# A change to a kernel

A Trainium2 kernel in raw Bass. Each change is traced through the code before it is run; then its result is given, and at the end why.

## The inputs

The reference program's inputs, by name, type and shape:

~~~text
x: float32 [16, 128, 256]
ctx_512: float32 [16, 128, 64]
L0_attn_w_qkv: float32 [768, 256]
L0_attn_wo: float32 [256, 256]
L0_attn_lambda_q1: float32 [16]
L0_attn_lambda_q2: float32 [16]
L0_attn_lambda_k1: float32 [16]
L0_attn_lambda_k2: float32 [16]
L0_attn_gamma: float32 [256]
L0_attn_beta: float32 [256]
L0_ffn_w_router: float32 [8, 256]
L0_ffn_wg: float32 [8, 640, 256]
L0_ffn_wu: float32 [8, 640, 256]
L0_ffn_wd: float32 [8, 256, 640]
L0_ffn_sg: float32 [2, 640, 256]
L0_ffn_su: float32 [2, 640, 256]
L0_ffn_sd: float32 [2, 256, 640]
~~~

## The kernel

This version passes the check below. Parts that the changes do not touch are left out, as marked.

~~~python
from contextlib import ExitStack
import concourse.bass as bass
from concourse import mybir
F32 = mybir.dt.float32
F16 = mybir.dt.float16
ALU = mybir.AluOpType
ACT = mybir.ActivationFunctionType
AX = mybir.AxisListType
P = 128
B, S, E = 16, 128, 256
T = B * S
EC = E // P
HEADS = 16
KV, GRP = 8, 4
SUB, SD = 32, 8
# ... lines 16 to 20 left out
WSCALE = 256.0
INIT_LAMBDA = 0.8
LN_EPS = 1e-5
NE, NSH, TOPK, I = 8, 2, 2, 640
NX = NE + NSH
IC = I // P
PW = EC * I
HALVES = ((0, 3), (3, 5))
G = 4
NG, GT = B // G, G * P
STEPS = NSH * IC
# ... lines 32 to 36 left out
RINGS = (
# ... lines 38 to 45 left out
    (1, (("apv0", 2, 0), ("abk0", 2, 0), ("cpv0", 4, 0), ("cbk0", 4, 0))),
# ... lines 47 to 52 stand in the diff
    def __init__(self, sem, n, b, k=0):
        self.sem, self.n, self.b, self.k = sem, n, b, k
# ... lines 55 to 60 left out
class Turns:
    def __init__(self, rings, readers):
        self.readers, self.at, self.last = readers, {}, {}
# ... lines 64 to 70 left out
    def wait(self, pe, name, b, f=0):
        key = self.last[name, b, f]
        if key:
            sem, per = self.readers[key[0]]
            pe.wait_ge(sem, per * key[1] + (key[2] + 1 if per == FILLS else per))
class Attention:
    pass
def build(nc, a, out):
    ctx = ExitStack()
    sems = ExitStack()
    with sems, ctx:
        def sb(name, shape, dt=F32):
            return ctx.enter_context(nc.sbuf_tensor(name, shape, dt))
        def sem(name):
            return sems.enter_context(nc.semaphore(name))
        x_row = sb("x_row", [P, B, RW])
        x_all = x_row[:, :, 0:E]
        wst = sb("wst", [P, 2, PW])
        wsh = sb("wsh", [P, NSH, 3, 2, PW], F16)
        xin = sb("xin", [P, XR, RW])
        lg = sb("lg", [P, B, NE])
        id16, id32 = sb("id16", [P, P], F16), sb("id32", [P, P])
# ... lines 93 to 98 stand in the diff
        wq_hi, wq_lo = sb("wq_hi", [P, EC, 3 * E], F16), sb("wq_lo", [P, EC, 3 * E], F16)
        wo_hi, wo_lo = sb("wo_hi", [P, EC, E], F16), sb("wo_lo", [P, EC, E], F16)
        wr_hi, wr_lo = sb("wr_hi", [P, EC, NE], F16), sb("wr_lo", [P, EC, NE], F16)
        wr_st = sb("wr_st", [P, EC, NE])
# ... lines 103 to 108 left out
        def attention_tiles(p, vheads):
# ... lines 110 to 118 left out
            t.ve, t.rstd, t.pad = sb(p + "ve", [P, 1]), sb(p + "rstd", [P, 1]), sb(p + "pad", [P, 1])
# ... lines 120 to 127 left out
            t.s_bn, t.s_mv = sem(p + "bn"), sem(p + "mv")
            t.s_var, t.s_rstd_ok = sem(p + "var"), sem(p + "rstd_ok")
            return t
        x1_ready, x2_ready = sem("x1_ready"), sem("x2_ready")
        A = attention_tiles("a_", HEADS)
        C = attention_tiles("c_", KV)
        a_one, c_one, a_out = ps[:, 4, :], ps[:, 5, :], ps[:, 7, :]
# ... lines 135 to 141 left out
        A.x2t_hi, A.x2t_lo = sb("a_x2t_hi", [P, EC, P], F16), sb("a_x2t_lo", [P, EC, P], F16)
        A.s_xT, A.s_xhi, A.s_xlo, A.s_qk, A.s_vp = (sem("a_" + n) for n in ("xT", "xhi", "xlo", "qk", "vp"))
        A.s_rdve, A.s_rope = sem("a_rdve"), sem("a_rope")
        A.s_ge, A.s_gavg, A.s_g2, A.s_gp, A.s_gs = (sem("a_" + n) for n in ("ge", "gavg", "g2", "gp", "gs"))
# ... lines 146 to 151 stand in the diff
        s_set, s_pset = sem("s_set"), sem("s_pset")
        s_lam, s_lam_exp = sem("s_lam"), sem("s_lam_exp")
        s_x, s_ctx = [sem(f"s_x{k}") for k in range(3)], sem("s_ctx")
        N_CONST = 9
        flat = wst[:].rearrange("p k n -> p (k n)")
# ... lines 157 to 160 left out
        s_xwhi, s_xwlo = sem("s_xwhi"), sem("s_xwlo")
        xs = nc.dram_tensor("xs", (ROWS, RW), F32, kind="Internal").ap()
        acc = nc.dram_tensor("acc", (P + T, E), F32, kind="Internal").ap()
        def load_piece(sp, row, k):
            sp.dma_start(wst[:, k % 2, :], a["wx"][bass.ds(row, 1)].rearrange("o p n -> (o p) n")
                         ).then_inc(s_wst[k % 2], 16)
        def split_high(act, m, k, dst, half=None):
            if half != 1:
                act.wait_ge(s_wst[k % 2], 16 * (m + k // 2) + 16)
            c = slice(0, PW) if half is None else slice(half * PW // 2, (half + 1) * PW // 2)
            ins = act.activation(dst[:, c], wst[:, k % 2, c], ACT.Copy, scale=WSCALE)
            if half != 0:
                ins.then_inc(s_xwhi, 1)
        def split_low(dve, m, k, dst, hi, half=None):
            if half != 1:
                dve.wait_ge(s_xwhi, m + 1)
            c = slice(0, PW) if half is None else slice(half * PW // 2, (half + 1) * PW // 2)
            ins = dve.scalar_tensor_tensor(out=dst[:, c], in0=wst[:, k % 2, c], scalar=WSCALE, in1=hi[:, c],
                                           op0=ALU.mult, op1=ALU.subtract)
            if half != 0:
# ... lines 181 to 186 stand in the diff
            "aqT": (A.s_qm_in, 1), "akT": (A.s_kt_in, 1), "are": (A.s_reqt, 1),
# ... lines 188 to 197 left out
        def _(sp):
            xv = a["x"].rearrange("(b p) c -> p b c", p=P)
            sp.dma_start(x_all[:, 0:1, :], xv[:, 0:1, :]).then_inc(s_x[0], 16)
            sp.dma_start(id32[:], a["id32"]).then_inc(s_id, 16)
            sp.dma_start(wq_st, a["wqkvT"].rearrange("(c p) n -> p c n", p=P)).then_inc(s_wq, 16)
            for dst, src in ((id16, "id16"), (cos, "cos"), (sin, "sin"), (mask4, "mask4"),
                             (grp8, "grp8"), (gam, "gamma"), (bet, "beta")):
                sp.dma_start(dst[:], a[src]).then_inc(s_const, 16)
            sp.dma_start(lam_in[:], a["lams"].rearrange("p (k n) -> p k n", k=4)).then_inc(s_const, 16)
            sp.dma_start(mhalf[:], a["mhalf"]).then_inc(s_const, 16)
            sp.dma_start(x_all[:, 1:4, :], xv[:, 1:4, :]).then_inc(s_x[1], 16)
            sp.dma_start(wo_st, a["woT"].rearrange("(c p) n -> p c n", p=P)).then_inc(s_w, 16)
# ... lines 210 to 342 left out
        def _(act):
# ... lines 344 to 402 left out
            def exp(t, b, f):
                act.wait_ge(t.s_expfill, FILLS * b + f + 1)
                act.activation(t.pt[:, f, :, :].rearrange("p j n -> p (j n)"), score_bank(t, "e", b, f), ACT.Exp,
                               scale=(E // HEADS if t is A else SD) ** -0.5).then_inc(t.s_exped, 1)
            def ot_in(t, b, k):
                act.wait_ge(t.s_pv, 2 * b + k + 1)
                act.activation(t.ot[:, k, :], t.m[:, k, :], ACT.Copy).then_inc(t.s_ot[k], 1)
            def y_high(b):
                act.wait_ge(A.s_ynT, b + 1)
                act.activation(A.yt_hi[:], a_out[:, 0:E].rearrange("p (c n) -> p c n", c=EC),
                               ACT.Copy).then_inc(A.s_yhi, 1)
            def x2_high(b):
# ... lines 415 to 421 stand in the diff
                    exp(A, n - 2, 0)
# ... lines 423 to 435 left out
                if live(n - 1):
                    kt_in(A, a_one, n - 1)
                if live(n - 2):
# ... lines 439 to 444 stand in the diff
                if live(n - 4):
                    exp(C, n - 4, 0)
# ... lines 447 to 457 stand in the diff
                    exp(C, n - 4, 4)
                    exp(C, n - 4, 5)
# ... lines 460 to 465 stand in the diff
                if live(n - 3):
# ... lines 467 to 469 left out
                k, half = divmod(n - SHARED_HIGH, 2)
                if 0 <= k < NSH * 3:
# ... lines 472 to 477 stand in the diff
                body(n)
        @block.vector
        def _(dve):
            def weights_low(n, lo, hi, st):
                dve.wait_ge(s_whi, n)
                dve.scalar_tensor_tensor(out=lo[:], in0=st, scalar=WSCALE, in1=hi[:],
                                         op0=ALU.mult, op1=ALU.subtract).then_inc(s_set, 1)
            def setup():
                lq = lam_in[:].rearrange("p (q two) n -> p q two n", two=2)
                dve.tensor_tensor(lam_pr[:], lq[:, :, 0, :], lq[:, :, 1, :], ALU.mult).then_inc(s_set, 1)
                dve.wait_ge(s_set, 2)
                dve.tensor_reduce(lam_s[:], lam_pr[:], AX.X, ALU.add).then_inc(s_lam, 1)
# ... lines 490 to 492 left out
                dve.tensor_tensor(lam[:], lam_s[:, 0:1], lam_s[:, 1:2], ALU.subtract).then_inc(s_set, 1)
                dve.wait_ge(s_set, 5)
                dve.tensor_scalar(lam[:], lam[:], INIT_LAMBDA, None, ALU.add).then_inc(s_set, 1)
# ... lines 496 to 572 left out
            def add_self(b):
# ... lines 574 to 576 left out
                dve.scalar_tensor_tensor(out=A.y2[:], in0=a_out[:, 0:E], scalar=(1.0 - INIT_LAMBDA) / WSCALE,
                                         in1=x_all[:, b, :], op0=ALU.mult, op1=ALU.add).then_inc(A.s_add, 1)
# ... lines 579 to 581 left out
            def cross_mix(b):
                dve.wait_ge(C.s_rd, b + 1)
                for k in range(2):
                    o = C.m[:, k, :].rearrange("p (i g d) -> p i g d", i=4, g=4)[:, :, :, 0:SD]
                    dve.tensor_tensor(C.t1[:, k * P:(k + 1) * P].rearrange("p (g i d) -> p i g d", g=4, i=4), o,
                                      C.rd[:, 16 * k:16 * k + 16].rearrange("p (i g) -> p i g", i=4).unsqueeze(3)
                                      .to_broadcast([P, 4, 4, SD]), ALU.mult).then_inc(C.s_mix, 1)
            def cross_moments(b):
                dve.wait_ge(C.s_bn, b + 1)
                if b:
                    dve.wait_ge(x2_ready, b)
                dve.memset(C.pad[:], 0.0)
                dve.bn_aggr(C.mv[:], C.bn[:]).then_inc(C.s_mv, 1)
            def x2_low(b):
                dve.wait_ge(A.s_x2hi, b + 1)
                dve.tensor_tensor(A.x2t_lo[:], c_one[:, 0:E].rearrange("p (c n) -> p c n", c=EC), A.x2t_hi[:],
                                  ALU.subtract).then_inc(A.s_x2lo, 1)
# ... lines 599 to 604 stand in the diff
                    largest(C, n - 4, 1)
# ... lines 606 to 611 stand in the diff
                if live(n - 3):
# ... lines 613 to 617 left out
                    logits(n - 7)
# ... lines 619 to 626 stand in the diff
                    largest(A, n - 1, 0)
# ... lines 628 to 630 left out
                    moments(A, A.bn2, A.mv2, n - 3, A.s_bn2, A.s_mv2)
# ... lines 632 to 637 stand in the diff
                if live(n - 1):
                    largest(A, n - 1, 4)
                if live(n - 2):
                    mix_half(n - 2, 1)
# ... lines 642 to 647 stand in the diff
                    x_low(n)
# ... lines 649 to 662 left out
                if live(n - 5):
# ... lines 664 to 675 stand in the diff
                body(n)
                k, half = divmod(n - SHARED_HIGH - 2, 2)
                if 0 <= k < NSH * 3:
                    split_low(dve, k, k, wsh[:, k // 3, k % 3, 1, :], wsh[:, k // 3, k % 3, 0, :], half)
        @block.tensor
        def _(pe):
# ... lines 682 to 802 left out
            def x2_T(b):
                pe.wait_ge(x2_ready, b + 1)
# ... lines 805 to 808 left out
            def route(b):
                if b == 0:
                    pe.wait_ge(s_set, 4)
                pe.wait_ge(A.s_x2lo, b + 1)
# ... lines 813 to 818 stand in the diff
                    pe.matmul(ps[:, 5, 512 - WARM:], warm_in[:, 0:P], warm_in[:, 0:WARM], start=True, stop=True)
            def body(n):
# ... lines 821 to 826 left out
                if live(n - 2):
# ... lines 828 to 833 stand in the diff
                    route(n - 7)
# ... lines 835 to 859 left out
                if live(n - 1):
# ... lines 861 to 866 stand in the diff
                    exp_scores(A, n - 2, 6)
                    exp_scores(A, n - 2, 7)
                if live(n - 4):
# ... lines 870 to 875 stand in the diff
                    max_scores(A, n - 1, 0)
# ... lines 877 to 881 left out
                    values_self(n - 2, 1)
# ... lines 883 to 888 stand in the diff
                    if n == 1:
# ... lines 890 to 900 left out
                if live(n - 1):
# ... lines 902 to 907 stand in the diff
                    keep_warm(26)
                if live(n - 1):
                    max_scores(A, n - 1, 6)
                if live(n - 4):
                    exp_scores(C, n - 4, 4)
                    exp_scores(C, n - 4, 5)
# ... lines 914 to 919 stand in the diff
                if live(n - 1):
# ... lines 921 to 937 left out
                if live(n - 3):
                    max_scores(C, n - 3, 0)
# ... lines 940 to 945 stand in the diff
        ctx.close()
        ctx = top
        experts(nc, a, out, ctx, sems, ps, x_all, x_row, wst, wsh, lg, id16, id32, xin, xs, acc,
                s_xwlo, load_piece, split_high, split_low)
def experts(nc, a, out, ctx, sems, ps, x_all, x_row, wst, wsh, lg, id16, id32, xin, xs, acc,
            s_xwlo, load_piece, split_high, split_low):
    def sb(name, shape, dt=F32):
        return ctx.enter_context(nc.sbuf_tensor(name, shape, dt))
    def sem(name):
        return sems.enter_context(nc.semaphore(name))
    U32, I32 = mybir.dt.uint32, mybir.dt.int32
    BE = B * NE
    wr = sb("wr", [P, NE * 3, 2, PW], F16)
# ... lines 959 to 961 left out
    ht_hi, ht_lo = sb("ht_hi", [P, 2, GT], F16), sb("ht_lo", [P, 2, GT], F16)
# ... lines 963 to 966 left out
    before, tile_no = sb("before", [P, NE, NE]), sb("tile_no", [P, TILES])
    nought = sb("nought", [P, P], F16)
    above, ones = sb("above", [P, P], F16), sb("ones", [P, P], F16)
    early = [y_sb[:].rearrange("p k c -> p (k c)"), hs[:].bitcast(F32).rearrange("p k c -> p (k c)")]
    sg, key = sb("sg", [P, B, NE]), early[1][:, 0:BE].rearrange("p (b e) -> p b e", e=NE)
# ... lines 972 to 974 left out
    hits = sb("hits", [P, NE, B], F16)
    incl, slot = (early[1][:, k * BE:(k + 1) * BE].rearrange("p (e b) -> p e b", b=B) for k in (1, 2))
# ... lines 977 to 983 left out
    bn, mv = sb("e_bn", [P, B, 6]), sb("e_mv", [P, B, 2])
    BL = B // LOADS
    ve, rs, mr, mh = sb("e_ve", [P, BL]), sb("e_rs", [P, B]), sb("e_mr", [P, B]), sb("e_mh", [P, BL])
# ... lines 987 to 989 left out
    def sums(g):
        return ps[:, pair(g):pair(g) + 2, :].rearrange("p k (t c) -> p (k t) c", c=E)
    def turned_x(g):
        return ps[:, pair(g):pair(g) + 2, :]
# ... lines 994 to 1003 stand in the diff
# ... lines 1004 to 1007 left out
    f_hhi, f_hlo = sem("f_hhi"), sem("f_hlo")
    f_hT, f_hTin = sem("f_hT"), [sem("f_hTin0"), sem("f_hTin1")]
# ... lines 1010 to 1026 stand in the diff
    with nc.Block() as block:
        @block.sync
        def _(sp):
            for dst, src in ((rev, "rev"), (reset, "reset"), (tile_rows, "tile_rows"), (before, "before"),
                             (tile_no, "tile_no"), (above, "above"), (ones, "ones")):
# ... lines 1032 to 1049 stand in the diff
                        for g in range(NG):
                            sp.wait_ge(f_scat[g], 16 * TOPK * G)
                else:
                    sp.wait_ge(f_acc, 16 * (n - XR + 1))
                sp.dma_start(xin[:, n % XR, :], xsv[n]).then_inc(f_xin[n % XR], 16)
# ... lines 1055 to 1059 left out
            sp.wait_ge(f_acc, 16 * TILES)
            for k in range(LOADS):
                sp.dma_start(x_all[:, BL * k:BL * k + BL, :], rows[:, BL * k:BL * k + BL, :]).then_inc(c_ld[k], 16)
            for k in range(LOADS):
                sp.wait_ge(c_n, BL * (k + 1))
                sp.dma_start(out[k * BL * P:(k + 1) * BL * P, :].rearrange("(b p) c -> p b c", p=P),
                             x_all[:, BL * k:BL * k + BL, :]).then_inc(c_out, 16)
            sp.wait_ge(c_out, 16 * LOADS)
# ... lines 1068 to 1074 stand in the diff
                bs = slice(G * g, G * g + G)
                if k:
                    pool.wait_ge(f_scat[g], 16 * G)
# ... lines 1078 to 1084 left out
            def add_tile(n):
# ... lines 1086 to 1088 left out
                else:
                    pool.wait_ge(f_init, 16 * NG)
                row = xin[:, n % XR, E:E + 1].bitcast(U32)
                pool.indirect_dma_start(acc, bass.IndirectOffsetOnAxis(ap=row, axis=0), y_sb[:, n % 2, :], None,
                                        compute_op=ALU.add).then_inc(f_acc, 16)
            for n in range(TILES):
                add_tile(n)
# ... lines 1096 to 1110 stand in the diff
        def _(act):
# ... lines 1112 to 1118 stand in the diff
                act.wait_ge(f_up, h + 1)
                if not isinstance(h, int) or h >= 2:
                    act.wait_ge(f_hlo, h - 1)
                act.activation(th[:, k % 2, 0:n], gate[:, k % 2, 0:n], ACT.Silu, scale=1.0 / WSCALE
                               ).then_inc(f_th, 1)
# ... lines 1124 to 1141 stand in the diff
            def y_out(n):
# ... lines 1143 to 1145 left out
                act.activation(y_sb[:, n % 2, :], yr, ACT.Copy, scale=xin[:, n % XR, E + 1:E + 2]).then_inc(f_y, 1)
            def x_high(n, k):
# ... lines 1148 to 1155 stand in the diff
                    silu(HL + s, s, GT)
                    hidden_high(HL + s, s, ht_hi[:, s % 2, 0:GT])
# ... lines 1158 to 1162 left out
            def unit(n, i, m, k):
# ... lines 1164 to 1172 left out
                act.activation(ht[:, 0:HALVES[0][1], :, :].rearrange("p j r n -> p (j r n)"), htp[0],
                               ACT.Copy).then_inc(f_hTin[0], 1)
# ... lines 1175 to 1180 left out
        def _(dve):
            steps = Steps(f_dve, 200, 0)
            st = lambda ins: (steps.mark(ins), steps.wait(dve))
# ... lines 1184 to 1187 left out
            def scores():
                dve.wait_ge(f_exp, 1)
                dve.wait_ge(f_const, 16 * N_CONST)
                st(dve.tensor_scalar(sg[:], sg[:], 1.0, None, ALU.add))
                st(dve.reciprocal(sg[:], sg[:]))
            def choose(k):
                st(dve.tensor_reduce(top[k][:], sg[:], AX.X, ALU.max))
                st(dve.tensor_tensor(key[:], sg[:], over_b(top[k][:], NE), ALU.is_ge))
                st(dve.tensor_tensor(key[:], key[:], over_e(rev[:], B), ALU.mult))
                st(dve.tensor_reduce(kmax[:], key[:], AX.X, ALU.max))
                st(dve.tensor_tensor(oh[k][:], key[:], over_b(kmax[:], NE), ALU.is_equal))
                if k == 0:
                    st(dve.scalar_tensor_tensor(out=sg[:], in0=oh[k][:], scalar=-2.0, in1=sg[:],
                                                op0=ALU.mult, op1=ALU.add))
                else:
                    dve.tensor_tensor(hits[:].rearrange("p e b -> p b e"), oh[0][:], oh[1][:],
                                      ALU.add).then_inc(f_hits, 1)
            def weights_of_choices():
                st(dve.tensor_tensor(den[:], top[0][:], top[1][:], ALU.add))
                st(dve.reciprocal(den[:], den[:]))
                for k in range(TOPK):
                    dve.scalar_tensor_tensor(out=wgt[k][:], in0=top[k][:], scalar=1.0 / WSCALE, in1=den[:],
                                             op0=ALU.mult, op1=ALU.mult).then_inc(f_wgt, 1)
            def ranks():
                dve.wait_ge(f_rank, 1)
# ... lines 1213 to 1219 stand in the diff
                st(dve.tensor_reduce(te[:], cmp1[:], AX.X, ALU.add))
                st(dve.tensor_tensor(cmp2[:], over_e(te[:], NE), before[:], ALU.mult))
                st(dve.tensor_reduce(off[:], cmp2[:], AX.X, ALU.add))
                st(dve.tensor_tensor(end[:], off[:], te[:], ALU.add))
                st(dve.tensor_scalar(off[:], off[:], float(P), None, ALU.mult))
            def slots():
                st(dve.tensor_tensor(slot[:], slot[:], off[:].unsqueeze(2).to_broadcast([P, NE, B]), ALU.add))
                for k in range(TOPK):
                    st(dve.tensor_tensor(key[:], slot[:].rearrange("p e b -> p b e"), oh[k][:], ALU.mult))
                    st(dve.tensor_reduce(slf[:], key[:], AX.X, ALU.add))
                    dve.tensor_copy(sl[k][:], slf[:]).then_inc(f_slots, 1)
                    dve.wait_ge(f_slots, k + 1)
            def tile_experts():
                st(dve.tensor_tensor(cmp3[:], tile_no[:].unsqueeze(2).to_broadcast([P, TILES, NE]),
                                     over_e(end[:], TILES), ALU.is_ge))
                st(dve.tensor_reduce(tef[:], cmp3[:], AX.X, ALU.add))
                st(dve.tensor_scalar(tef[:], tef[:], float(NE - 1), None, ALU.min))
# ... lines 1237 to 1243 stand in the diff
                t = th[:, k % 2, 0:n]
                dve.wait_ge(f_th, h + 1)
                dve.scalar_tensor_tensor(out=t, in0=t, scalar=1.0 / WSCALE, in1=up[:, k % 2, 0:n],
                                         op0=ALU.mult, op1=ALU.mult).then_inc(f_hid, 1)
            def hidden_low(h, k, dst, hi):
                dve.wait_ge(f_hhi, h + 1)
                dve.tensor_tensor(dst, th[:, k % 2, 0:dst.shape[-1]], hi, ALU.subtract).then_inc(f_hlo, 1)
            def spread(b):
                dve.wait_ge(c_ld[b // BL], 16)
                st(dve.bn_stats(bn[:, b, :], x_all[:, b, :]))
                dve.bn_aggr(mv[:, b, :], bn[:, b, :]).then_inc(c_var, 1)
            def add_group(g):
                dve.wait_ge(f_gdown, g + 1)
                dve.wait_ge(f_scat[g], 16 * TOPK * G)
                for t in range(2):
                    xa = x_all[:, G * g + 2 * t:G * g + 2 * t + 2, :]
# ... lines 1260 to 1302 stand in the diff
                for s in range(STEPS):
                    swiglu(HL + s, s, GT)
                    hidden_low(HL + s, s, ht_lo[:, s % 2, 0:GT], ht_hi[:, s % 2, 0:GT])
# ... lines 1306 to 1337 left out
            for b in range(G * EG, B):
                dve.wait_ge(f_gy, 2 * EG + (b - G * EG) // 2 + 1)
                spread(b)
        @block.tensor
        def _(pe):
            def group_T(g):
                for t in range(G):
                    for c in range(EC):
                        ins = pe.transpose(turned_x(g)[:, c, t * P:(t + 1) * P], x_all[:, G * g + t, c * P:(c + 1) * P],
                                           id32[:])
                ins.then_inc(f_gT, 1)
            def split_products(o, ls, rs_, first=True, last=True):
                n, m = 0, 3 * len(ls)
                for l, r in zip(ls, rs_):
                    for x, y in ((0, 0), (0, 1), (1, 0)):
                        ins = pe.matmul(o, l[x], r[y], start=(first and n == 0), stop=(last and n == m - 1),
                                        skip_group_check=not (first and last))
                        n += 1
                return ins
            def group_up(g, h, s):
                e, j = s // IC, s % IC
                if not isinstance(h, int) or h >= 2:
                    pe.wait_ge(f_hid, h - 1)
# ... lines 1361 to 1367 stand in the diff
                ins.then_inc(f_up, 1)
            def group_down(g, h, s):
                e, j, p = s // IC, s % IC, s % 2
                if s == 0:
                    for k in range(G // 2):
# ... lines 1373 to 1403 stand in the diff
                for c in range(EC):
                    ins = pe.transpose(xrp[:, c * P:(c + 1) * P], xin[:, n % XR, c * P:(c + 1) * P], id32[:])
                ins.then_inc(f_xT, 1)
            def tile_up(n, k, half, w):
                pe.wait_ge(f_hid, HR + 2 * n + half - 1)
# ... lines 1409 to 1416 left out
            def h_T(n, half):
                pe.wait_ge(f_hlo, HR + 2 * n + half + 1)
# ... lines 1419 to 1424 left out
            def down(n, w):
                for half in range(2):
                    pe.wait_ge(f_hTin[half], n + 1)
                if not isinstance(n, int) or n:
                    pe.wait_ge(f_y, n)
                split_products(yr, [(ht[:, j, 0, :], ht[:, j, 1, :]) for j in range(IC)],
                               [(w(2, 0, j * E, E), w(2, 1, j * E, E)) for j in range(IC)]).then_inc(f_down, 1)
# ... lines 1432 to 1444 stand in the diff
                if n == 0:
                    group_down(EG - 1, HR - 1, STEPS - 1)
# ... lines 1447 to 1456 left out
                else:
                    pe.wait_ge(f_gy, 2 * EG)
# ... lines 1459 to 1524 left out
~~~

## The check

Each version is built for the chip and then run in the instruction-level simulator with its race detector on. The run must end, and the outputs must be finite and agree with the reference within bounds. A version can fail by a data race, a semaphore race, a deadlock, NaN or inf, wrong values, a read of memory that it has not written, or a refusal by the build. The simulator fills memory that was never written with NaN and refuses most reads of bytes that still belong to an earlier tile. The race detector takes semaphore waits and drains, with what follows from them, as order. Queue order serves between TensorE's matmuls and transposes, except in the row-tile case below; on another engine it does not order a compute instruction's write after an earlier compute instruction's read, whatever the distance. It also counts as data races, when nothing orders them, two engines on one PSUM bank and 32-partition quadrant, reads included; two matmuls from different row tiles of one tiling mode into one bank and quadrant; and two Pool instructions in which different Q7 cores both read or both write the same 16 partitions, the cores being counted from each operand's start partition. A wait on an engine's compute instruction covers its earlier compute instructions. Most reads of SBUF or PSUM bytes last written under another tensor's name are refused, padding included.

## Change 1, to the kernel above

~~~diff
--- before.py
+++ after.py
@@ -47,6 +47,12 @@
     (1, (("yT", 3, 0), ("cbk1", 5, 0), ("out", 3, 0), ("apv1", 2, 0), ("abk1", 2, 0), ("gm", 2, 0), ("cpv1", 4, 0))),
 )
 ITERATIONS = B + 7
+HOLD = 20
+UNITS = 2 * STEPS
+SPARE = {key: k for k, key in enumerate(
+    [(17, p) for p in (3, 4, 5, 6, 7)] + [(n, p) for n in (18, 19) for p in (1, 2, 3, 4, 5, 6, 7)]
+    + [(20, p) for p in (3, 5, 7)] + [(21, 5)])}
+assert len(SPARE) == UNITS + 3
 WARM = 240
 SHARED_HIGH = 3
 class Steps:
@@ -93,6 +99,7 @@
         mhalf, eps = sb("mhalf", [P, 1]), sb("eps", [P, 1])
         ps = ctx.enter_context(nc.psum_tensor("ps", [P, 8, 512], F32))
         top = ctx
+        wr_at = nc.sbuf_base
         ctx = ExitStack()
         ctx_all = sb("ctx_all", [P, B, CTX])
         zero = sb("zero", [P, RW])
@@ -146,6 +153,11 @@
         A.s_yn, A.s_ynT, A.s_yhi, A.s_ylo, A.s_wo = (sem("a_" + n) for n in ("yn", "ynT", "yhi", "ylo", "wo"))
         A.s_add, A.s_bn2, A.s_mv2 = sem("a_add"), sem("a_bn2"), sem("a_mv2")
         A.s_x2T, A.s_x2hi, A.s_x2lo, A.s_lgm, A.s_lgc = (sem("a_" + n) for n in ("x2T", "x2hi", "x2lo", "lgm", "lgc"))
+        pre_hi, pre_lo = sb("pre_hi", [P, EC, GT], F16), sb("pre_lo", [P, EC, GT], F16)
+        pre_h = sb("pre_h", [P, 2, GT // 2])
+        sb("below_hold", [P, wr_at + HOLD * 4 * PW - nc.sbuf_base], mybir.dt.uint8)
+        hold = sb("hold", [P, 2, STEPS, GT], F16)
+        p_pe, p_act, p_dve, p_hhi, p_hlo = sem("p_pe"), sem("p_act"), sem("p_dve"), sem("p_hhi"), sem("p_hlo")
         s_const, s_id = sem("s_const"), sem("s_id")
         s_wq, s_w = sem("s_wq"), sem("s_w")
         s_whi = sem("s_whi")
@@ -181,6 +193,9 @@
                 ins.then_inc(s_xwlo, 1)
         def live(b):
             return 0 <= b < B
+        def unit_rows(u):
+            p = u // STEPS
+            return slice(p * GT // 2, (p + 1) * GT // 2)
         turns = Turns(RINGS, {
             "am": (A.s_maxed, FILLS), "cm": (C.s_maxed, FILLS), "ae": (A.s_exped, FILLS), "ce": (C.s_exped, FILLS),
             "xT": (A.s_xlo, 1), "qk": (A.s_rdve, 3), "v": (A.s_vin, 1),
@@ -415,7 +430,31 @@
                 act.wait_ge(A.s_x2T, b + 1)
                 act.activation(A.x2t_hi[:], c_one[:, 0:E].rearrange("p (c n) -> p c n", c=EC),
                                ACT.Copy).then_inc(A.s_x2hi, 1)
+            def pre_high(p):
+                c = slice(p * GT // 2, (p + 1) * GT // 2)
+                act.wait_ge(p_pe, p + 1)
+                act.activation(pre_hi[:, :, c], a_one.rearrange("p (c n) -> p c n", c=EC), ACT.Copy
+                               ).then_inc(p_act, 1)
+            def pre_silu(u):
+                act.wait_ge(p_pe, u + 3)
+                if u >= 2:
+                    act.wait_ge(p_hlo, u - 1)
+                act.activation(pre_h[:, u % 2, :], a_one[:, 0:GT // 2], ACT.Silu, scale=1.0 / WSCALE
+                               ).then_inc(p_act, 1)
+            def pre_hidden_high(u):
+                act.wait_ge(p_dve, u + 3)
+                act.activation(hold[:, 0, u % STEPS, unit_rows(u)], pre_h[:, u % 2, :], ACT.Copy).then_inc(p_hhi, 1)
+            def spare(n, at):
+                if (n, at) in SPARE:
+                    u = SPARE[n, at] - 2
+                    if u < 0:
+                        pre_high(u + 2)
+                    if u >= 1:
+                        pre_hidden_high(u - 1)
+                    if 0 <= u < UNITS:
+                        pre_silu(u)
             def body(n):
+                spare(n, 1)
                 if live(n - 5):
                     ot_in(C, n - 5, 1)
                 if live(n - 2):
@@ -439,6 +478,8 @@
                     exp(A, n - 2, 7)
                 if live(n - 3):
                     cross_k_high(n - 3)
+                spare(n, 2)
+                spare(n, 3)
                 if live(n - 2):
                     ot_in(A, n - 2, 0)
                     ot_in(A, n - 2, 1)
@@ -447,11 +488,13 @@
                     exp(C, n - 4, 1)
                 if live(n - 1):
                     v_in(n - 1)
+                spare(n, 4)
                 if live(n - 4):
                     exp(C, n - 4, 2)
                     exp(C, n - 4, 3)
                 if live(n - 6):
                     x2_high(n - 6)
+                spare(n, 5)
                 if live(n):
                     x_high(n)
                 if live(n - 4):
@@ -460,6 +503,7 @@
                 if live(n - 3):
                     cross_q_high(n - 3)
                     kt_in(C, c_one, n - 3)
+                spare(n, 6)
                 if live(n - 4):
                     exp(C, n - 4, 6)
                     exp(C, n - 4, 7)
@@ -472,6 +516,7 @@
                     split_high(act, 0, k, wsh[:, k // 3, k % 3, 0, :], half)
                 if live(n - 1):
                     reqt_in(A, a_one, n - 1)
+                spare(n, 7)
             body(0)
             setup()
             for n in range(1, ITERATIONS):
@@ -599,6 +644,28 @@
             def logits(b):
                 dve.wait_ge(A.s_lgm, b + 1)
                 dve.tensor_scalar(lg[:, b, :], c_one[:, E:E + NE], 1.0 / WSCALE, None, ALU.mult).then_inc(A.s_lgc, 1)
+            def pre_low(p):
+                c = slice(p * GT // 2, (p + 1) * GT // 2)
+                dve.wait_ge(p_act, p + 1)
+                dve.tensor_tensor(pre_lo[:, :, c], a_one.rearrange("p (c n) -> p c n", c=EC), pre_hi[:, :, c],
+                                  ALU.subtract).then_inc(p_dve, 1)
+            def pre_gated(u):
+                dve.wait_ge(p_act, u + 3)
+                dve.scalar_tensor_tensor(out=pre_h[:, u % 2, :], in0=pre_h[:, u % 2, :], scalar=1.0 / WSCALE,
+                                         in1=a_one[:, GT // 2:], op0=ALU.mult, op1=ALU.mult).then_inc(p_dve, 1)
+            def pre_hidden_low(u):
+                dve.wait_ge(p_hhi, u + 1)
+                dve.tensor_tensor(hold[:, 1, u % STEPS, unit_rows(u)], pre_h[:, u % 2, :],
+                                  hold[:, 0, u % STEPS, unit_rows(u)], ALU.subtract).then_inc(p_hlo, 1)
+            def spare(n, at):
+                if (n, at) in SPARE:
+                    u = SPARE[n, at] - 2
+                    if u < 0:
+                        pre_low(u + 2)
+                    if u >= 1:
+                        pre_hidden_low(u - 1)
+                    if 0 <= u < UNITS:
+                        pre_gated(u)
             def body(n):
                 if live(n - 4):
                     largest(C, n - 4, 0)
@@ -606,6 +673,7 @@
                     largest(C, n - 4, 2)
                     largest(C, n - 4, 3)
                     largest(C, n - 4, 4)
+                    spare(n, 1)
                     largest(C, n - 4, 5)
                 if live(n - 1):
                     qm_in(A, a_one, n - 1)
@@ -619,8 +687,10 @@
                 if live(n - 5):
                     cross_divide(n - 5)
                     cross_mix(n - 5)
+                spare(n, 2)
                 if live(n - 4):
                     reqt_in(C, c_one, n - 4)
+                spare(n, 3)
                 if live(n - 3):
                     add_self(n - 3)
                 if live(n - 1):
@@ -632,6 +702,7 @@
                 if live(n - 1):
                     largest(A, n - 1, 2)
                     largest(A, n - 1, 3)
+                spare(n, 4)
                 if live(n - 2):
                     mix_divide(n - 2)
                     mix_lambda(n - 2)
@@ -642,6 +713,7 @@
                     mix_half(n - 2, 0)
                 if live(n - 6):
                     x2_low(n - 6)
+                spare(n, 5)
                 if live(n - 1):
                     largest(A, n - 1, 5)
                 if live(n):
@@ -664,12 +736,14 @@
                     spread(C, C.y, C.bn, n - 5, C.s_y, C.s_bn)
                 if live(n - 2):
                     group_out(n - 2)
+                spare(n, 6)
                 if live(n):
                     rope_first(n)
                 if live(n - 5):
                     cross_moments(n - 5)
                 if live(n):
                     rope_straight(n)
+                spare(n, 7)
             body(0)
             setup()
             for n in range(1, ITERATIONS):
@@ -813,6 +887,37 @@
                 turns.wait(pe, "rt", b)
                 split_matmul(c_one[:, E:E + NE], lambda c: A.x2t_hi[:, c, :], lambda c: A.x2t_lo[:, c, :],
                              lambda c: wr_hi[:, c, :], lambda c: wr_lo[:, c, :], EC).then_inc(A.s_lgm, 1)
+            def pre_T(p):
+                if p == 0:
+                    pe.wait_ge(x2_ready, G)
+                else:
+                    pe.wait_ge(p_dve, p)
+                for t in range(G // 2):
+                    for c in range(EC):
+                        ins = pe.transpose(a_one[:, c * GT // 2 + t * P:c * GT // 2 + (t + 1) * P],
+                                           x_all[:, p * G // 2 + t, c * P:(c + 1) * P], id32[:])
+                ins.then_inc(p_pe, 1)
+            def pre_up(u):
+                if u == 0:
+                    pe.wait_ge(s_xwlo, 3 * NSH)
+                pe.wait_ge(p_dve, u + 2)
+                e, j = u % STEPS // IC, u % IC
+                for m in range(2):
+                    n = 0
+                    for c in range(EC):
+                        at = slice(c * I + j * P, c * I + (j + 1) * P)
+                        for l, x in ((0, pre_hi), (0, pre_lo), (1, pre_hi)):
+                            ins = pe.matmul(a_one[:, m * GT // 2:(m + 1) * GT // 2], wsh[:, e, m, l, at],
+                                            x[:, c, unit_rows(u)], start=(n == 0), stop=(n == 3 * EC - 1))
+                            n += 1
+                ins.then_inc(p_pe, 1)
+            def spare(n, at):
+                if (n, at) in SPARE:
+                    u = SPARE[n, at] - 2
+                    if u < 0:
+                        pre_T(u + 2)
+                    elif u < UNITS:
+                        pre_up(u)
             warm_in = id32[:].bitcast(F16)
             def keep_warm(k):
                 for _ in range(k):
@@ -828,6 +933,7 @@
                     exp_scores(A, n - 2, 1)
                 if live(n - 4):
                     max_scores(C, n - 4, 3)
+                spare(n, 1)
                 if n in (2, 3):
                     keep_warm(2)
                 if live(n - 7):
@@ -861,6 +967,7 @@
                     stack_k(A, a_one, n - 1)
                 if live(n - 5):
                     back_T(C, n - 5, 1)
+                spare(n, 2)
                 if n in (2, 3):
                     keep_warm(2)
                 if live(n - 2):
@@ -870,6 +977,7 @@
                     restack(C, c_one, n - 4)
                 if live(n - 3):
                     out_project(n - 3)
+                spare(n, 3)
                 if n == 1:
                     keep_warm(8)
                 if live(n - 1):
@@ -883,6 +991,7 @@
                 if live(n - 4):
                     exp_scores(C, n - 4, 0)
                     exp_scores(C, n - 4, 1)
+                spare(n, 4)
                 if live(n - 1):
                     max_scores(A, n - 1, 2)
                     max_scores(A, n - 1, 3)
@@ -902,6 +1011,7 @@
                     max_scores(A, n - 1, 5)
                 if live(n - 6):
                     x2_T(n - 6)
+                spare(n, 5)
                 if live(n):
                     x_T(n)
                 if n == 0:
@@ -914,6 +1024,7 @@
                     values_cross(n - 4, 0)
                 if live(n - 3):
                     stack_k(C, c_one, n - 3)
+                spare(n, 6)
                 if live(n - 4):
                     exp_scores(C, n - 4, 6)
                     exp_scores(C, n - 4, 7)
@@ -940,6 +1051,7 @@
                     max_scores(C, n - 3, 1)
                 if live(n - 4):
                     back_T(C, n - 4, 0)
+                spare(n, 7)
             for n in range(ITERATIONS):
                 body(n)
         attention.close()
@@ -994,10 +1106,11 @@
     yr = ps[:, 4, 0:E]
     htp = [ps[:, 5 + 2 * k, :].bitcast(F16)[:, 0:(c1 - c0) * 2 * P] for k, (c0, c1) in enumerate(HALVES)]
     xrp = ps[:, 6, 0:E]
-    rank, total = ps[:, 7, 0:BE], ps[:, 7, 256:256 + BE]
+    rank, total = ps[:, 3, 0:BE], ps[:, 3, 256:256 + BE]
     f_const, f_dve, f_nought = sem("f_const"), sem("f_dve"), sem("f_nought")
     f_neg, f_exp, f_hits, f_rank, f_slots, f_tiles = (
         sem("f_neg"), sem("f_exp"), sem("f_hits"), sem("f_rank"), sem("f_slots"), sem("f_tiles"))
+    f_ranked = sem("f_ranked")
     f_scat = [sem(f"f_scat{g}") for g in range(NG)]
     f_wcol, f_wgt, f_init = sem("f_wcol"), sem("f_wgt"), sem("f_init")
     f_gT, f_ghi, f_glo = sem("f_gT"), sem("f_ghi"), sem("f_glo")
@@ -1010,17 +1123,22 @@
     f_gdown, f_gy = sem("f_gdown"), sem("f_gy")
     f_down, f_y = sem("f_down"), sem("f_y")
     f_acc = sem("f_acc")
-    c_mh, c_var, c_ve, c_rs, c_mr, c_nmr, c_n, c_out = (sem("w_" + n_) for n_ in (
-        "mh", "var", "ve", "rs", "mr", "nmr", "n", "out"))
+    c_var, c_pow, c_n, c_out = (sem("w_" + n_) for n_ in ("var", "pow", "n", "out"))
+    POWERS = 4
     c_ld = [sem(f"w_ld{k}") for k in range(LOADS)]
     N_CONST = 7
     EG = NG - 1
-    HR = STEPS * EG
+    HR = STEPS * (EG - 1)
     HL = HR + 2 * TILES
-    PPG = NE * 3 // EG
+    NP = NE * 3
+    FIRST = NP - STEPS * (EG - 1)
+    def pieces_of(g, s):
+        return range(FIRST) if g == 0 else (FIRST + STEPS * (g - 1) + s,)
+    held = wr[:, HOLD:HOLD + 4, :, :].rearrange("p q r n -> p (q r n)").rearrange(
+        "p (r s n) -> p r s n", r=2, s=STEPS)
     SPREAD_FROM, NORM_FROM = 3, 4
     ADD_AT, TURN_AT = STEPS - 4, STEPS - 3
-    first_piece = lambda g: STEPS - PPG if g == 0 else 0
+    RANK_AT = STEPS - 2
     def routed_tiles(eng, unit):
         for k in range(TILES):
             unit(k, 0, 0, k)
@@ -1032,18 +1150,18 @@
                 sp.dma_start(dst[:], a[src]).then_inc(f_const, 16)
             xsv = xs.rearrange("(n p) c -> n p c", p=P)
             rows = acc[P:P + T, :].rearrange("(b p) c -> p b c", p=P)
-            def piece(q, s):
+            def piece(q):
                 sp.wait_ge(s_xwlo, NSH * 3 + q - 1)
-                load_piece(sp, q, s)
+                load_piece(sp, q, q)
             def first_sum(g):
                 sp.wait_ge(f_gy, 2 * g + 2)
                 sp.dma_start(rows[:, G * g:G * g + G, :], x_all[:, G * g:G * g + G, :]).then_inc(f_init, 16)
             sp.dma_start(rows[:, G * EG:, :], x_all[:, G * EG:, :]).then_inc(f_init, 16)
-            for g in range(EG):
-                for s in range(PPG):
-                    piece(PPG * g + s, s)
-                if g:
-                    first_sum(g - 1)
+            for q in range(NP):
+                piece(q)
+                if q == FIRST + STEPS - 1:
+                    first_sum(0)
+            first_sum(1)
             def load_tile(n):
                 if n < XR:
                     if n == 0:
@@ -1068,7 +1186,7 @@
         @block.gpsimd
         def _(pool):
             pool.memset(nought[:], 0.0).then_inc(f_nought, 1)
-            pool.memset(mh[:], -0.5).then_inc(c_mh, 1)
+            pool.memset(mh[:], -0.5).then_inc(f_nought, 1)
             pool.wait_ge(f_wgt, TOPK)
             pool.wait_ge(f_slots, TOPK)
             def scatter(g, k, nth):
@@ -1096,15 +1214,15 @@
             def power(k):
                 pool.wait_ge(c_var, BL * (k + 1))
                 t = slice(k * BL, (k + 1) * BL)
-                pool.tensor_scalar(ve[:], mv[:, t, 1], LN_EPS, None, ALU.add).then_inc(c_ve, 1)
-                pool.wait_ge(c_ve, k + 1)
+                pool.tensor_scalar(ve[:], mv[:, t, 1], LN_EPS, None, ALU.add).then_inc(c_pow, 1)
+                pool.wait_ge(c_pow, POWERS * k + 1)
                 if k == 0:
-                    pool.wait_ge(c_mh, 1)
-                pool.tensor_tensor(rs[:, t], ve[:], mh[:], ALU.pow).then_inc(c_rs, 1)
-                pool.wait_ge(c_rs, k + 1)
-                pool.tensor_tensor(mr[:, t], mv[:, t, 0], rs[:, t], ALU.mult).then_inc(c_mr, 1)
-                pool.wait_ge(c_mr, k + 1)
-                pool.tensor_scalar(mr[:, t], mr[:, t], -1.0, None, ALU.mult).then_inc(c_nmr, 1)
+                    pool.wait_ge(f_nought, 2)
+                pool.tensor_tensor(rs[:, t], ve[:], mh[:], ALU.pow).then_inc(c_pow, 1)
+                pool.wait_ge(c_pow, POWERS * k + 2)
+                pool.tensor_tensor(mr[:, t], mv[:, t, 0], rs[:, t], ALU.mult).then_inc(c_pow, 1)
+                pool.wait_ge(c_pow, POWERS * k + 3)
+                pool.tensor_scalar(mr[:, t], mr[:, t], -1.0, None, ALU.mult).then_inc(c_pow, 1)
             for k in range(LOADS):
                 power(k)
         @block.scalar
@@ -1112,7 +1230,7 @@
             act.wait_ge(f_neg, 1)
             act.activation(sg[:], sg[:], ACT.Exp, scale=-1.0).then_inc(f_exp, 1)
             def group_high(g):
-                act.wait_ge(f_gT, g + 1)
+                act.wait_ge(f_gT, g)
                 for c in range(EC):
                     act.activation(xg_hi[:, c, :], turned_x(g)[:, c, :], ACT.Copy).then_inc(f_ghi, 1)
             def silu(h, k, n):
@@ -1124,18 +1242,21 @@
             def hidden_high(h, k, dst):
                 act.wait_ge(f_hid, h + 1)
                 act.activation(dst, th[:, k % 2, 0:dst.shape[-1]], ACT.Copy).then_inc(f_hhi, 1)
+            def piece_high(q):
+                if q == HOLD:
+                    act.wait_ge(f_gdown, 1)
+                split_high(act, 0, NSH * 3 + q, wr[:, q, 0, :])
             def group(g):
                 for s in range(STEPS):
-                    h = STEPS * g + s
+                    h = STEPS * (g - 1) + s
                     silu(h, s, GT)
-                    k = s - first_piece(g)
-                    if 0 <= k < PPG:
-                        split_high(act, NSH * 3 // 2 + PPG // 2 * g, k, wr[:, PPG * g + k, 0, :])
-                    if s == STEPS - 1 and g < NG - 1:
+                    for q in pieces_of(g, s):
+                        piece_high(q)
+                    if s == STEPS - 1:
                         group_high(g + 1)
                     hidden_high(h, s, ht_hi[:, s % 2, 0:GT])
             def norm(k):
-                act.wait_ge(c_nmr, k + 1)
+                act.wait_ge(c_pow, POWERS * (k + 1))
                 for b in range(k * BL, (k + 1) * BL):
                     act.activation(x_all[:, b, :], x_all[:, b, :], ACT.Identity, bias=mr[:, b:b + 1],
                                    scale=rs[:, b:b + 1]).then_inc(c_n, 1)
@@ -1148,8 +1269,10 @@
                 act.wait_ge(f_xT, n + 1)
                 act.activation(xr_hi[:, k % 2, :, :].rearrange("p c n -> p (c n)"), xrp,
                                ACT.Copy).then_inc(f_xhi, 1)
-            group_high(0)
-            for g in range(EG):
+            group_high(1)
+            for q in pieces_of(0, 0):
+                piece_high(q)
+            for g in range(1, EG):
                 group(g)
             def last_group():
                 for s in range(STEPS):
@@ -1213,7 +1336,8 @@
                 flat = lambda v: v.rearrange("p e b -> p (e b)")
                 st(dve.tensor_tensor_scan(flat(incl), reset[:], total, 0.0, ALU.mult, ALU.add))
                 st(dve.tensor_tensor(flat(slot), flat(incl), total, ALU.subtract))
-                st(dve.tensor_tensor(flat(slot), flat(slot), rank, ALU.add))
+                dve.tensor_tensor(flat(slot), flat(slot), rank, ALU.add).then_inc(f_ranked, 1)
+                dve.wait_ge(f_ranked, 1)
             def offsets():
                 st(dve.tensor_tensor(cmp1[:], incl[:, :, B - 1:B].to_broadcast([P, NE, T // P]),
                                      over_e(tile_rows[:], NE), ALU.is_gt))
@@ -1237,7 +1361,7 @@
                 dve.tensor_scalar(tei[:], tef[:], 3.0, None, ALU.mult).then_inc(f_tiles, 1)
             def group_low(g):
                 for c in range(EC):
-                    dve.wait_ge(f_ghi, EC * g + c + 1)
+                    dve.wait_ge(f_ghi, EC * (g - 1) + c + 1)
                     dve.tensor_tensor(xg_lo[:, c, :], turned_x(g)[:, c, :], xg_hi[:, c, :], ALU.subtract
                                       ).then_inc(f_glo, 1)
             def swiglu(h, k, n):
@@ -1260,43 +1384,40 @@
                     dve.scalar_tensor_tensor(out=xa, in0=ps[:, pair(g) + t, :].rearrange("p (b c) -> p b c", c=E),
                                              scalar=1.0 / WSCALE, in1=xa, op0=ALU.mult, op1=ALU.add
                                              ).then_inc(f_gy, 1)
-            def piece_low(g, s, half):
-                k = s - first_piece(g)
-                if 0 <= k < PPG:
-                    w = wr[:, PPG * g + k, :, :]
-                    split_low(dve, NSH * 3 + PPG * g + k, k, w[:, 1, :], w[:, 0, :], half)
-            def group(g, extra=None):
+            def piece_low(q, half=None):
+                w = wr[:, q, :, :]
+                split_low(dve, NSH * 3 + q, q, w[:, 1, :], w[:, 0, :], half)
+            def group(g):
                 for s in range(STEPS):
-                    h = STEPS * g + s
+                    h = STEPS * (g - 1) + s
                     swiglu(h, s, GT)
-                    if s == STEPS - 1 and g < NG - 1:
+                    if s == STEPS - 1:
                         group_low(g + 1)
-                    piece_low(g, s, 0)
+                    for q in pieces_of(g, s):
+                        piece_low(q, 0)
                     hidden_low(h, s, ht_lo[:, s % 2, 0:GT], ht_hi[:, s % 2, 0:GT])
-                    if s == ADD_AT and g:
+                    if s == ADD_AT:
                         add_group(g - 1)
-                    piece_low(g, s, 1)
-                    if extra:
-                        extra(s)
-            def routing(s):
-                if s == 0:
-                    scores()
-                    choose(0)
-                elif s == 1:
-                    choose(1)
-                elif s == 2:
-                    weights_of_choices()
-                elif s == 4:
-                    ranks()
-                elif s == 5:
-                    offsets()
-                elif s == 6:
-                    slots()
-                elif s == 7:
-                    tile_experts()
+                    for q in pieces_of(g, s):
+                        piece_low(q, 1)
+                    if g == 1 and s == 0:
+                        slots()
+                    elif g == 1 and s == 1:
+                        tile_experts()
+            def routing():
+                scores()
+                choose(0)
+                group_low(1)
+                choose(1)
+                piece_low(0)
+                weights_of_choices()
+                piece_low(1)
+                ranks()
+                piece_low(2)
+                offsets()
+                piece_low(3)
             dve.tensor_scalar(sg[:], lg[:], -87.0, None, ALU.max).then_inc(f_neg, 1)
-            group_low(0)
-            group(0, extra=routing)
+            routing()
             for g in range(1, EG):
                 group(g)
             def last_group():
@@ -1361,7 +1482,7 @@
                 for dst, m in ((gate, 0), (up, 1)):
                     for c in range(EC):
                         if s == 0 and m == 0:
-                            pe.wait_ge(f_glo, EC * g + c + 1)
+                            pe.wait_ge(f_glo, EC * (g - 1) + c + 1)
                         at = slice(c * I + j * P, c * I + (j + 1) * P)
                         ins = split_products(dst[:, s % 2, :], [(wsh[:, e, m, 0, at], wsh[:, e, m, 1, at])],
                                              [(xg_hi[:, c, :], xg_lo[:, c, :])], c == 0, c == EC - 1)
@@ -1373,31 +1494,35 @@
                         pe.matmul(ps[:, pair(g) + k, :].rearrange("p (j n) -> p j n", n=P), nought[:],
                                   nought[:].unsqueeze(1).to_broadcast([P, 512 // P, P]),
                                   start=True, stop=False, skip_group_check=True)
-                pe.wait_ge(f_hlo, h + 1)
+                if g:
+                    pe.wait_ge(f_hlo, h + 1)
                 for t in range(G):
                     r = slice(t * P, (t + 1) * P)
-                    ins = split_products(sums(g)[:, t, :], [(ht_hi[:, p, r], ht_lo[:, p, r])],
+                    ins = split_products(sums(g)[:, t, :],
+                                         [(ht_hi[:, p, r], ht_lo[:, p, r]) if g else
+                                          (held[:, 0, s, r], held[:, 1, s, r])],
                                          [(wsh[:, e, 2, 0, j * E:(j + 1) * E], wsh[:, e, 2, 1, j * E:(j + 1) * E])],
                                          first=False, last=(s == STEPS - 1))
                 if s == STEPS - 1:
                     ins.then_inc(f_gdown, 1)
-            def group(g, rank_at=None):
+            def rank_products():
+                pe.wait_ge(f_const, 16 * N_CONST)
+                pe.wait_ge(f_hits, 1)
+                hf = hits[:].rearrange("p e b -> p (e b)")
+                pe.matmul(rank, above[:], hf, start=True, stop=True)
+                pe.matmul(total, ones[:], hf, start=True, stop=True).then_inc(f_rank, 1)
+            def group(g):
                 for s in range(STEPS):
-                    h = STEPS * g + s
+                    h = STEPS * (g - 1) + s
+                    if h == 1:
+                        pe.wait_ge(f_ranked, 1)
                     group_up(g, h, s)
-                    if s == rank_at:
-                        pe.wait_ge(f_const, 16 * N_CONST)
-                        pe.wait_ge(f_hits, 1)
-                        hf = hits[:].rearrange("p e b -> p (e b)")
-                        pe.matmul(rank, above[:], hf, start=True, stop=True)
-                        pe.matmul(total, ones[:], hf, start=True, stop=True).then_inc(f_rank, 1)
                     if s:
                         group_down(g, h - 1, s - 1)
-                    elif g:
+                    elif g > 1:
                         group_down(g - 1, h - 1, STEPS - 1)
                     if s == TURN_AT:
-                        if g:
-                            pe.wait_ge(f_gy, 2 * g)
+                        pe.wait_ge(f_gy, 2 * g)
                         group_T(g + 1)
             def x_T(n):
                 pe.wait_ge(f_xin[n % XR], 16 * (n // XR + 1))
@@ -1432,13 +1557,17 @@
             def weights_of(n):
                 e = pe.value_load(tei[0:1, bass.ds(n, 1)], min_val=0, max_val=3 * (NE - 1))
                 return lambda m, r, lo, w_: wr[:, bass.ds(e + m, 1), r, lo:lo + w_].rearrange("p o n -> p (o n)")
-            group_T(0)
-            pe.wait_ge(f_nought, 1)
-            for g in range(EG):
-                group(g, rank_at=None if g else 3)
+            group_T(1)
+            pe.wait_ge(f_nought, 2)
+            for s in range(STEPS):
+                group_down(0, None, s)
+                if s == RANK_AT:
+                    rank_products()
+            for g in range(1, EG):
+                group(g)
             pe.wait_ge(s_xwlo, 3 * NX)
             pe.wait_ge(f_tiles, 1)
-            pe.wait_ge(f_glo, EC * NG)
+            pe.wait_ge(f_glo, EC * EG)
             x_T(0)
             w = weights_of(0)
             for n in range(TILES):
~~~

### Trace

1. The diff, in order.
- Constants: HOLD=20, UNITS=2*STEPS=20, the SPARE slot table, an assert.
- `wr_at = nc.sbuf_base`, taken before the inner ExitStack.
- New attention tensors `pre_hi`, `pre_lo`, `pre_h`, `below_hold`, `hold`; semaphores p_pe, p_act, p_dve, p_hhi, p_hlo.
- ACT, DVE and PE gain `pre_*` helpers and `spare(n, at)` calls, whose PSUM accesses are all in `a_one` (PSUM bank 4).
- In experts, rank/total move from bank 7 to bank 3, with f_ranked added. Four c_ semaphores merge into c_pow, and c_mh folds into f_nought.
- Group 0 drops its up-projection. HR becomes STEPS*(EG-1), pieces are redistributed, and `held` is a view of `wr`.
- SP's piece loop is rewritten, and the ACT/DVE/PE group loops and their thresholds (f_gT, f_ghi, f_glo) shift by one group.

2. SPARE. The entries are 5 (n=17) + 14 (n=18, 19) + 3 (n=20) + 1 (n=21) = 23, and UNITS+3 = 23, so the assert holds. Keys 0 and 1 give u=-2 and -1 (pre_T 0 and 1), keys 2 to 21 give u=0 to 19, and key 22 gives u=20, which only finishes unit 19. All three engines walk the keys in the same order.

3. Handshake on bank 4. Does a new write catch an old reader?
- pre_T(0) waits `x2_ready` ≥ 4, then p_pe=1. pre_high(0) waits p_pe ≥ 1, then p_act=1. pre_low(0) waits p_act ≥ 1, then p_dve=1. pre_T(1) waits p_dve ≥ 1.
- pre_up(0) waits p_dve ≥ 2 and p_pe becomes 3. pre_silu(0) waits p_pe ≥ 3, p_act=3. pre_gated(0) waits p_act ≥ 3, p_dve=3. pre_up(1) waits p_dve ≥ 3, which covers both readers.
- Last, u=19: pre_up waits p_dve ≥ 21, which is pre_gated(18).

The chain alternates strictly. Other users of bank 4 at n=17 and 18 sit partly in left-out ring lines, so no claim is made there.

4. pre_h and wsh. pre_silu(2) rewrites pre_h slot 0 after `act.wait_ge(p_hlo, u - 1)` = 1, that is pre_hidden_low(0), the slot's last reader. pre_hidden_high(u) waits p_dve ≥ u+3, its own gated product. pre_hidden_low(u) waits p_hhi ≥ u+1. The wsh halves finish on DVE at n = 5 to 16, and pre_up(0) waits s_xwlo ≥ 6 = 3*NSH. Closed.

5. Placement of `hold`. PW = 2*640 = 1280 elements. One wr piece is 2*1280*2 = 5120 bytes = 4*PW, so wr piece 20 starts 102400 bytes into `wr`. `wr` is the first `sb` printed in experts, allocated after the inner context closes, so the addresses and the r, s, n order match. The design carries the hidden values from `hold` into `wr` by address alone.

6. Who writes those bytes, and under what name, before the first read?
- Writers: `act.activation(hold[:, 0, u % STEPS, unit_rows(u)], ...)` and `dve.tensor_tensor(hold[:, 1, u % STEPS, unit_rows(u)], ...)`. Both write through tensor `hold`.
- Reader: group_down(0, None, s) takes `(held[:, 0, s, r], held[:, 1, s, r])`, and held is `wr[:, HOLD:HOLD + 4, :, :].rearrange(...)`. It reads through tensor `wr`.
- `hold` is not among the arguments of `experts(...)`, unlike x_all, wst and wsh, which are passed as handles.

Could a printed write under `wr` reach pieces 20 to 23 first? Pieces are written by split_high/split_low into `wr[:, q, ...]`. FIRST = 24 - 20 = 4, so setup covers q = 0 to 3, g=1 covers 4 to 13 and g=2 covers 14 to 23. Piece 20 also waits `act.wait_ge(f_gdown, 1)`, which comes after group 0's last down product. So at the read, the last writer's name is `hold`. The check refuses most reads of bytes last written under another tensor's name. The PE meets this at group_down(0, None, 0), on every schedule, once its opening nought products are issued.

7. Would a deadlock stop the run before that read? PE enters with group_T(1), then waits f_nought ≥ 2, met by two Pool memsets with no wait before them. group_down(0) skips the f_hlo wait (`if g:`), so nothing blocks its first product. In attention, keys are in the same order on all engines, and every wait names an earlier key or an earlier stage of the same key.

8. Rest of experts, briefly.
- rank_products at s=8 waits f_hits from choose(1). DVE reaches that after group_low(1), fed by ACT group_high(1), which waits f_gT ≥ 1 from group_T(1). No cycle.
- Piece 20's f_gdown wait is met in group 0.
- first_sum(0), issued after q=13, waits f_gy ≥ 2 from add_group(0) at g=1, s=6. Pieces up to 13 are already requested by then, so DVE is not held back.
- PE waits f_ranked at h=1 before the slot-1 up products, which suits bank 3 if `up` spans it; that definition is left out.
- c_pow counts 4 per load in Pool order, each step waiting on the previous one: 1, 2, 3, then norm at 4(k+1). mh is covered by f_nought ≥ 2.

9. Semaphores: five p_ ones and f_ranked are added, while mh, ve, rs, mr and nmr give way to pow (minus 4), a net of 2. The full total cannot be formed from the printed lines.

10. Weighing. The handshakes, counts and byte layout hold where printed. The fault met on every schedule is step 6: the first matmul on `held` reads through `wr` bytes that only `hold` wrote. Unseen bank-4 neighbours in attention could add a race, but nothing printed shows one. The forecast is a refused read of another tensor's bytes.

Verdict before the run: it reads memory that it has not written, or goes out of bounds (chance of passing: 8 in 100).

### Result

The version read memory that it had not written, or went out of bounds.

~~~text
RuntimeError: Attempt to read data for sbuf tensor wr (id: 89) accessed memory that's potentially conflicting with
  - hold (line 89, 
~~~

## Trying a fix

Step 6 found it: `wr (id: 89)` is the reading tensor, reached through `held`, and `hold` is the conflicting name; the text is cut after `line 89, `. The repair must read under the writing name, so `hold` itself goes to `experts`; `wr` must stay whole for `bass.ds(e + m, 1)`.

~~~diff
--- before.py
+++ after.py
@@ -1059,7 +1059,7 @@
         ctx = top
         experts(nc, a, out, ctx, sems, ps, x_all, x_row, wst, wsh, lg, id16, id32, xin, xs, acc,
-                s_xwlo, load_piece, split_high, split_low)
+                s_xwlo, load_piece, split_high, split_low, hold)
 def experts(nc, a, out, ctx, sems, ps, x_all, x_row, wst, wsh, lg, id16, id32, xin, xs, acc,
-            s_xwlo, load_piece, split_high, split_low):
+            s_xwlo, load_piece, split_high, split_low, hold):
     def sb(name, shape, dt=F32):
         return ctx.enter_context(nc.sbuf_tensor(name, shape, dt))
@@ -1135,6 +1135,4 @@
     def pieces_of(g, s):
         return range(FIRST) if g == 0 else (FIRST + STEPS * (g - 1) + s,)
-    held = wr[:, HOLD:HOLD + 4, :, :].rearrange("p q r n -> p (q r n)").rearrange(
-        "p (r s n) -> p r s n", r=2, s=STEPS)
     SPREAD_FROM, NORM_FROM = 3, 4
     ADD_AT, TURN_AT = STEPS - 4, STEPS - 3
@@ -1501,5 +1499,5 @@
                     ins = split_products(sums(g)[:, t, :],
                                          [(ht_hi[:, p, r], ht_lo[:, p, r]) if g else
-                                          (held[:, 0, s, r], held[:, 1, s, r])],
+                                          (hold[:, 0, s, r], hold[:, 1, s, r])],
                                          [(wsh[:, e, 2, 0, j * E:(j + 1) * E], wsh[:, e, 2, 1, j * E:(j + 1) * E])],
                                          first=False, last=(s == STEPS - 1))
~~~

The down products of group 0 now read the bytes under the name that wrote them, with the same four indices and no added space. Pieces 20 to 23 overwrite them under `wr` only after `f_gdown` reaches 1. The remaining risks are the use of a handle after its allocation scope has closed, and a race or wrong value that the refused read had hidden, for instance on bank 4. A pass is more likely than not. Chance of passing: 77 in 100.

The patched version passed the check.

The run confirms that reading group 0's hidden values through `hold` passes the check. The same bytes at the same addresses feed the same products in the same order, so the patch quiets the naming rule and leaves the work as it was; it adds no wait and gives up no part of the change. It does not show what a chip would do, since the patched version was not run on one.

## Why change 1 failed

The rule that decides is the check's own: most reads of SBUF or PSUM bytes last written under another tensor's name are refused, even where address and layout match, and the matmul's read of `held` is such a read. Before the change, group 0's down products took `ht_hi` and `ht_lo`, which `experts` writes and reads under those names.

By the code, a chip would read the same bytes either way: `split_high` writes its halves of pieces 20 to 23 only after `f_gdown`, and `split_low` writes the others after `split_high`. Only the checker objects, as far as the printed lines go.

The trace in hindsight. Steps 5 and 6 decided it, and their arithmetic (5120 and 102400 bytes) recounts correctly. One sentence of step 7 is too wide: not every wait names a key, since `pre_T(0)` waits `x2_ready` and `pre_up(0)` waits `s_xwlo`, as steps 3 and 4 say; the verdict does not rest on it. The bank-4 neighbours of step 3 and the span of `up` in step 8 rested on left-out lines; the patched version keeps those lines and passed, so neither raises a fault in the simulator, though the span of `up` itself stays unseen.

To carry over. When a change carries data across two tensors by placing them at one address, check that the reader uses the name under which the bytes were last written; equal addresses and layout do not satisfy this check.
